# A change to a kernel

A Trainium2 kernel in Tile for eight cores. Each change is traced through the code before it is run; then its result is given, and at the end why.

## The inputs

From the reference program:

~~~python
kernel_name = 'mk_adj_preln_d2_adj_r2_d45499'
_drawn_inputs = setup_float32
def setup_float32(seed: int=0):
    np.random.seed(seed)
    _w = jnp.asarray
    def _rec_inputs():
        import jax
        import jax.numpy as jnp
        _gk = jax.random.key(0)
        x = -8.776e-05 + 1 * jax.random.normal(jax.random.fold_in(_gk, 1), (10000, 128), jnp.float32)
        _a = jax.random.bernoulli(jax.random.fold_in(_gk, 2), 0.0016, (10000, 10000))
        _a = jnp.logical_or(_a, jnp.eye(10000, dtype=bool))
        _af = _a.astype(jnp.float32)
        _af = _af * jax.random.uniform(jax.random.fold_in(_gk, 3), (10000, 10000), jnp.float32, 0.05, 1)
        adj = _af
        return (x, adj)
    x, adj = _rec_inputs()
    def _L0_gnn_setup():
        import jax, jax.numpy as jnp
        import numpy as np
        N_USER = 10000
        N_ITEM = 10000
        HID = 128
        key = jax.random.key(0)
        k1, k2, k3, k4, k5, k6, k7 = jax.random.split(key, 7)
        scale = 1.0 / np.sqrt(HID)
        return {'user_feat': jax.random.normal(k1, (N_USER, HID), dtype=jnp.float32), 'item_feat': jax.random.normal(k2, (N_ITEM, HID), dtype=jnp.float32), 'adj': jax.random.uniform(k3, (N_USER, N_ITEM), dtype=jnp.float32), 'W_item': jax.random.uniform(k4, (HID, HID), dtype=jnp.float32, minval=-scale, maxval=scale), 'b_item': jax.random.uniform(k5, (HID,), dtype=jnp.float32, minval=-scale, maxval=scale), 'W_user': jax.random.uniform(k6, (HID, HID), dtype=jnp.float32, minval=-scale, maxval=scale), 'b_user': jax.random.uniform(k7, (HID,), dtype=jnp.float32, minval=-scale, maxval=scale)}
    _L0_gnn_all = _L0_gnn_setup()
    _L0_gnn_in = {k: v for k, v in _L0_gnn_all.items() if k in ('item_feat', 'W_item', 'b_item', 'W_user', 'b_user')}
    del _L0_gnn_all
    def _L1_gnn_setup():
        import jax, jax.numpy as jnp
        import numpy as np
        key = jax.random.key(0)
        k1, k2, k3, k4 = jax.random.split(key, 4)
        N, F_in, F_out = (4096, 128, 128)
        x = jax.random.normal(k1, (N, F_in), dtype=jnp.float32)
        adj = jax.random.uniform(k2, (N, N), dtype=jnp.float32)
        lim = 1.0 / np.sqrt(F_in)
        W = jax.random.uniform(k3, (F_out, F_in), dtype=jnp.float32, minval=-lim, maxval=lim)
        b = jax.random.uniform(k4, (F_out,), dtype=jnp.float32, minval=-lim, maxval=lim)
        return {'x': x, 'adj': adj, 'W': W, 'b': b}
    _L1_gnn_all = _L1_gnn_setup()
    _L1_gnn_in = {k: v for k, v in _L1_gnn_all.items() if k in ('W', 'b')}
    del _L1_gnn_all
    return {'x': x, 'adj': adj, 'L0_gnn_item_feat': _L0_gnn_in['item_feat'], 'L0_gnn_W_item': _L0_gnn_in['W_item'], 'L0_gnn_b_item': _L0_gnn_in['b_item'], 'L0_gnn_W_user': _L0_gnn_in['W_user'], 'L0_gnn_b_user': _L0_gnn_in['b_user'], 'L1_gnn_W': _L1_gnn_in['W'], 'L1_gnn_b': _L1_gnn_in['b']}
def setup_float32(seed=0):
    import zlib
    import numpy as np
    out = dict(_drawn_inputs(seed))
    spreads = {}
    factors = {}
    for name, (base, spread) in spreads.items():
        noise = np.random.default_rng([zlib.crc32(name.encode()), seed]).standard_normal(out[name].shape)
        drawn = base * np.exp(spread * noise) if base else spread * noise
        out[name] = jnp.asarray(drawn.astype(out[name].dtype))
    for name, factor in factors.items():
        out[name] = (out[name] * factor).astype(out[name].dtype)
    return out
def setup_inputs():
    return {k: jnp.asarray(v).astype(jnp.bfloat16) for k, v in setup_float32(0).items()}
~~~

## The kernel

This version passes the check below.

~~~python
import contextlib
from concourse import mybir
from concourse.masks import make_identity
BF16 = mybir.dt.bfloat16
F32 = mybir.dt.float32
U32 = mybir.dt.uint32
ACT = mybir.ActivationFunctionType
ALU = mybir.AluOpType
F = 128
RP = 1250
G = 10
NROW = [128] * 9 + [98]
NK = [8] * 9 + [7]
EPS = 1e-5
GROUPS = [list(range(8))]
BANKS = [[0, 1, 2, 3], [4, 5, 6, 7], [8, 9]]
ORDER = [0, 4, 8, 1, 5, 2, 6, 3, 7, 9]
CHUNKS = [(0, 1), (2, 3), (4,), (5, 6), (7, 8), (9,)]
N_BIG = 23
EARLY = [2, 14, 15, 16, 16, 17, 18, 18, 18, 0]
AHEAD = [0, 4, 4, 4, 4, 0, 0, 0, 0, 0]
HOLD = [0] * 7 + [6, 15, 0]
BEFORE = 17
LAG = [2, 2, 2, 2, 2, 1, 1, 1, 1, 1]
N_SMALL = 14
def input_shard_spec():
    rows = ("core_a", "core_b", "hbm")
    return {"x": (rows, None), "adj": (rows, None)}
def kernel(tc, ins, outs):
    nc = tc.nc
    x, adj, item = ins["x"], ins["adj"], ins["L0_gnn_item_feat"]
    ov = outs[0].rearrange("(r n) f -> r n f", r=8)
    mine = [nc.dram_tensor(f"mine{g}", [16, NK[g] * F], BF16) for g in range(G)]
    mo = [nc.dram_tensor(f"mo{g}", [n, F], BF16) for g, n in enumerate(NROW)]
    with (
        tc.sbuf_pool(name="const", bufs=1) as cp,
        tc.sbuf_pool(name="adjb", bufs=N_BIG) as apb,
        tc.sbuf_pool(name="adjs", bufs=N_SMALL) as aps,
        tc.sbuf_pool(name="stage", bufs=3) as sp,
        tc.sbuf_pool(name="work", bufs=2) as wp,
        tc.psum_pool(name="acc0", bufs=2) as pa0,
        tc.psum_pool(name="acc1", bufs=1) as pa1,
        tc.psum_pool(name="psm", bufs=1) as psm,
    ):
        sup = cp.tile([128, 79, F], BF16, name="sup")
        itm = cp.tile([128, 79, F + 2], BF16, name="itm")
        with contextlib.ExitStack() as es:
            es.enter_context(tc.manual_schedule())
            def load(g, h):
                t = sp.tile([128, 2, 2500], BF16, name="stg")
                base = 128 * g + 64 * h
                n = min(64, RP - base)
                if n == 64:
                    av = adj[base:base + 64, :].rearrange("(b r) (q c) -> q r b c", b=2, q=4)
                    for b in (((0,), (1,)) if (g, h) == (0, 0) else ((0, 1),)):
                        for q in range(4):
                            nc.sync.dma_start(out=t[32 * q:32 * q + 32, b[0]:b[-1] + 1, :],
                                              in_=av[q][:, b[0]:b[-1] + 1, :])
                else:
                    nc.gpsimd.memset(t[:, 1, :].bitcast(U32), 0)
                    av = adj[base:base + 32, :].rearrange("r (q c) -> q r c", q=4)
                    aw = adj[base + 32:base + n, :].rearrange("r (q c) -> q r c", q=4)
                    for q in range(4):
                        nc.sync.dma_start(out=t[32 * q:32 * q + n - 32, 1, :], in_=aw[q])
                    for q in range(4):
                        nc.sync.dma_start(out=t[32 * q:32 * q + 32, 0, :], in_=av[q])
                return t
            def new_tiles():
                return [(apb if len(c) > 1 else aps).tile([128, 4 * len(c), 128], U32,
                                                          name="adjB" if len(c) > 1 else "adjS") for c in CHUNKS]
            def flip(t, tiles, j, h, b, n):
                m = 64 * h + 32 * b
                c = CHUNKS[j]
                off = 64 * c[0]
                u = t[:, b:b + n, :].bitcast(U32).rearrange("p b (s u) -> p b s u", s=2)
                if j in (2, 5):
                    w = 4 if j == 2 else 3
                    nc.vector.transpose(
                        tiles[j][:, 0:w, m:m + 32 * n].rearrange("p t (b m) -> p b t m", b=n),
                        u[:, :, :, off:off + 16 * w].rearrange("p b s (c t) -> p b t s c", t=w))
                    if j == 5:
                        nc.vector.transpose(
                            tiles[5][:, 3, :].bitcast(BF16)[:, m:m + 32 * n].rearrange("p (b m) -> p b m", b=n),
                            t[:, b:b + n, :].rearrange("p b (s v) -> p b s v", s=2)[:, :, :, 1234:1250])
                else:
                    for i in range(n):
                        nc.vector.transpose(
                            tiles[j][:, :, m + 32 * i:m + 32 * i + 32],
                            u[:, i, :, off:off + 128].rearrange("p s (g c t) -> p g t s c", g=2, c=16, t=4))
            def lhs(tiles, k):
                if k == 78:
                    return tiles[5][:, 3, :].bitcast(BF16)[:, 0:128]
                c, i = k // 8, k % 8
                j = next(j for j, cc_ in enumerate(CHUNKS) if c in cc_)
                b = 4 * (c - CHUNKS[j][0]) + i // 2
                return tiles[j][:, b, :].bitcast(BF16).rearrange("p (m e) -> p m e", e=2)[:, :, i % 2]
            def slots(cols):
                return [k for c in cols for k in range(8 * c, 8 * c + NK[c])]
            adjT = {}
            st0 = [load(0, 0), load(0, 1)]
            iv = item.rearrange("(r o) f -> r o f", r=8)
            def load_item(g, eng):
                k = 8 if g < 9 else 6
                eng.dma_start(
                    out=sup[:, 8 * g:8 * g + k, :],
                    in_=iv[:, 128 * g:128 * g + 16 * k, :].rearrange("r (c k) f -> r c (k f)", k=k))
            xt = cp.tile([128, G, F], BF16, name="xt")
            nc.vector.memset(xt[:, 9, :], 0.0)
            nc.scalar.dma_start(out=xt[:, 0:9, :], in_=x[0:1152, :].rearrange("(g p) f -> p g f", p=128))
            nc.scalar.dma_start(out=xt[0:98, 9, :], in_=x[1152:1250, :])
            ident = cp.tile([128, 128], BF16, name="ident")
            make_identity(nc, ident[:])
            ones = cp.tile([128, 128], BF16, name="ones")
            nc.gpsimd.memset(ones[:], 1.0 / 128)
            epst = cp.tile([128, 1], F32, name="epst")
            nc.gpsimd.memset(epst[:], EPS)
            wld, bias = {}, {}
            def load_w(wn):
                wld[wn] = cp.tile([128, 128], BF16, name=f"ld{wn}")
                nc.gpsimd.dma_start(out=wld[wn][:], in_=ins[wn][:, :])
            def load_b(bn):
                t = cp.tile([128, F], BF16, name=f"B{bn}")
                nc.gpsimd.dma_start(out=t[:], in_=ins[bn].rearrange("(o f) -> o f", o=1)[:, :].to_broadcast([128, F]))
                bias[bn] = t
            for wn in ("L0_gnn_W_user", "L0_gnn_W_item", "L1_gnn_W"):
                load_w(wn)
            load_b("L0_gnn_b_user")
            for g in range(4):
                load_item(g, nc.gpsimd)
            for g in range(4, G):
                load_item(g, nc.sync)
            nc.sync.dma_start(out=sup[:, 78, :], in_=iv[:, 1234:1250, :])
            for bn in ("L0_gnn_b_item", "L1_gnn_b"):
                load_b(bn)
            zero = cp.tile([128, 512], BF16, name="zero")
            nc.gpsimd.memset(zero[:], 0.0)
            nc.gpsimd.dma_start(out=mine[9][:, :], in_=zero[0:112, 0:128])
            def transposed(src, dst):
                pt = psm.tile([128, 128], BF16, name="ptr")
                nc.tensor.transpose(pt[:], src, ident[:])
                nc.scalar.copy(dst, pt[:])
            wT = {}
            for wn in wld:
                wT[wn] = cp.tile([128, 128], BF16, name=f"T{wn}")
                transposed(wld[wn][:], wT[wn][:])
            acc1 = [pa1.tile([128, len(b), F], F32, name=f"accb{i}") for i, b in enumerate(BANKS)]
            slot = {g: (acc1[i], j) for i, b in enumerate(BANKS) for j, g in enumerate(b)}
            for i, b in enumerate(BANKS):
                nc.tensor.matmul(acc1[i][:].rearrange("p j f -> p (j f)"), zero[:, 0:128], zero[:, 0:128 * len(b)],
                                 start=True, stop=True, skip_group_check=True)
            nc.vector.memset(itm[:, 0:78, F:F + 2], 1.0)
            tiles = new_tiles()
            adjT[0] = tiles
            def copy_item(g):
                k = 8 if g < 9 else 6
                nc.vector.tensor_copy(itm[:, 8 * g:8 * g + k, 0:F], sup[:, 8 * g:8 * g + k, :])
            mv0 = cp.tile([128, G, 2], F32, name="mv0")
            rs0 = cp.tile([128, G], F32, name="rs0")
            nm0 = cp.tile([128, G], F32, name="nm0")
            def stats(lo, hi):
                for g in range(lo, hi):
                    st = wp.tile([128, 6], F32, name="bst")
                    nc.vector.bn_stats(st[:], xt[:, g, :])
                    nc.vector.bn_aggr(mv0[:, g, :], st[:])
            stats(0, G)
            nc.scalar.activation(rs0[:], mv0[:, :, 1], ACT.Sqrt, bias=epst[:])
            def flips(bs, js):
                for b in bs:
                    for j in js:
                        flip(st0[b // 2], tiles, j, b // 2, b % 2, 1)
            flips((0,), range(6))
            nc.vector.reciprocal(rs0[:], rs0[:])
            nc.vector.scalar_tensor_tensor(nm0[:], mv0[:, :, 0], -1.0, rs0[:], ALU.mult, ALU.mult)
            flips((1,), range(6))
            copy_item(0)
            copy_item(1)
            flips((2, 3), range(6))
            for g in range(2, 8):
                copy_item(g)
            copy_item(8)
            copy_item(9)
            valid = cp.tile([128, 1], F32, name="valid")
            nc.vector.tensor_reduce(valid[:], ident[:].rearrange("p (a b) -> p a b", b=16)[:, :, 14:16],
                                    mybir.AxisListType.XY, ALU.add)
            nc.vector.tensor_scalar(itm[:, 78, 0:F], sup[:, 78, :], valid[:], None, ALU.mult)
            nc.vector.tensor_copy(itm[:, 78, F:F + 1], valid[:])
            def layer0_mm(g, acc, cols):
                for k in slots(cols):
                    nc.tensor.matmul(acc[:], lhs(adjT[g], k), itm[:, k, 0:F + 1], start=(k == 0), stop=(k == 78))
            done = set()
            def layer1(r, c):
                bank, j = slot[r]
                done.add((r, c))
                for k in slots([c]):
                    nc.tensor.matmul(bank[:, j, :], lhs(adjT[r], k), sup[:, k, :],
                                     start=False, stop=(k == 78), skip_group_check=True)
            xs = cp.tile([128, G, F], F32, name="xs")
            dis = cp.tile([128, G], F32, name="dis")
            def warm(n):
                for _ in range(n):
                    nc.tensor.matmul(acc1[1][:].rearrange("p j f -> p (j f)"), zero[:, 0:128], zero[:, :],
                                     start=False, stop=False, skip_group_check=True)
            user = cp.tile([128, G, F], BF16, name="user")
            def user_act(lo, hi):
                for g in range(lo, hi):
                    nc.scalar.activation(user[:, g, :], xt[:, g, :], ACT.Relu, bias=nm0[:, g:g + 1], scale=rs0[:, g:g + 1])
            def user_mm(lo, hi):
                n = hi - lo
                pt = psm.tile([128, 4, 128], BF16, name="ptr")
                for i in range(n):
                    nc.tensor.transpose(pt[:, i, :], user[:, lo + i, :], ident[:])
                t = wp.tile([128, 4, 128], BF16, name="hTu", bufs=1)
                nc.scalar.copy(t[:, 0:n, :], pt[:, 0:n, :])
                warm(4)
                pu = psm.tile([128, 4, F], F32, name="ps")
                for i in range(n):
                    nc.tensor.matmul(pu[:, i, :], ones[:], bias["L0_gnn_b_user"][:], start=True, stop=False)
                    nc.tensor.matmul(pu[:, i, :], t[:, i, :], wT["L0_gnn_W_user"][:], start=False, stop=True)
                nc.scalar.copy(user[:, lo:hi, :], pu[:, 0:n, :])
            user_act(0, G)
            warm(6)
            for lo in (0, 4, 8):
                user_mm(lo, min(lo + 4, G))
            def self_loop(g, sd):
                bank, j = slot[g]
                nc.tensor.matmul(bank[:, j, :], ident[:], sd[:], start=False, stop=False, skip_group_check=True)
            pend = []
            def take(seq, n):
                for _ in range(min(n, len(seq))):
                    f, a = seq.pop(0)
                    f(*a)
            exchange = contextlib.ExitStack()
            cc = exchange.enter_context(tc.collective(replica_groups=GROUPS, shared_outs=[sup[:]], sems=G))
            last = None
            for g in range(G):
                fl = []
                if g == 0:
                    acc = pa0.tile([128, F + 1], F32, name="acc")
                    layer0_mm(0, acc, range(G))
                else:
                    acc = nxt
                    layer0_mm(g, acc, range(AHEAD[g - 1], G))
                if g + 1 < G:
                    nxt = pa0.tile([128, F + 1], F32, name="acc")
                if g + 1 < G:
                    s0, s1 = last or (load(g + 1, 0), load(g + 1, 1))
                    adjT[g + 1] = nt = new_tiles()
                    fl = [(flip, (s0, nt, j, 0, b, 1)) for j in (0, 1, 3, 4) for b in (0, 1)]
                    fl += [(flip, (s0, nt, j, 0, 0, 2)) for j in (2, 5)]
                    fl += [(flip, (s1, nt, j, 1, b, 1)) for j in (0, 1) for b in (0, 1)]
                    fl += [(flip, (s1, nt, 2, 1, 0, 2))]
                    fl += [(flip, (s1, nt, j, 1, b, 1)) for j in (3, 4) for b in (0, 1)]
                    fl += [(flip, (s1, nt, 5, 1, 0, 2))]
                todo = [(layer1, (r, c)) for c in range(G) for r in range(G)
                        if (r, c) not in done and max(r, c + LAG[g]) <= g]
                if g == 9:
                    todo = sorted(todo, key=lambda p: ORDER.index(p[1][0]))[0:BEFORE]
                ag = wp.tile([128, F], BF16, name="ag")
                nc.scalar.copy(ag[:], acc[:, 0:F])
                rsum = wp.tile([128, 1], F32, name="rsum")
                nc.scalar.copy(rsum[:], acc[:, F:F + 1])
                dg = wp.tile([128, 128], BF16, name="dg")
                nc.scalar.activation(dg[:], ident[:], ACT.Copy, scale=rsum[:])
                if g == 7:
                    last = (load(9, 0), load(9, 1))
                take(pend, 1)
                take(todo, 1)
                agT = wp.tile([128, 128], BF16, name="agT")
                transposed(ag[:], agT[:])
                take(todo, 1)
                py = psm.tile([128, F], F32, name="py")
                nc.tensor.matmul(py[:], ident[:], user[:, g, :], start=True, stop=False)
                nc.tensor.matmul(py[:], dg[:], bias["L0_gnn_b_item"][:], start=False, stop=False)
                nc.tensor.matmul(py[:], agT[:], wT["L0_gnn_W_item"][:], start=False, stop=True)
                take(todo, 1)
                take(fl, EARLY[g])
                x1 = xs[:, g, :]
                nc.vector.scalar_tensor_tensor(x1, py[:], 0.0, xt[:, g, :], ALU.max, ALU.add)
                isz = wp.tile([128, 1], F32, name="isz")
                nc.vector.tensor_scalar(isz[:], rsum[:], -1.0, None, ALU.is_equal)
                st = wp.tile([128, 6], F32, name="bst")
                nc.vector.bn_stats(st[:], x1)
                sq = wp.tile([128, 2], F32, name="sq")
                nc.vector.scalar_tensor_tensor(sq[:, 0:1], rsum[:], 1.0, isz[:], ALU.add, ALU.add)
                mv = wp.tile([128, 2], F32, name="bmv")
                nc.vector.bn_aggr(mv[:], st[:])
                nc.vector.tensor_scalar(sq[:, 1:2], mv[:, 1:2], EPS, None, ALU.add)
                rt = wp.tile([128, 2], F32, name="rt")
                nc.scalar.activation(rt[:], sq[:], ACT.Sqrt)
                take(fl, 1)
                ri = wp.tile([128, 2], F32, name="ri")
                nc.vector.reciprocal(ri[:], rt[:])
                nm = wp.tile([128, 1], F32, name="nm")
                nc.vector.scalar_tensor_tensor(nm[:], mv[:, 0:1], -1.0, ri[:, 1:2], ALU.mult, ALU.mult)
                nc.vector.scalar_tensor_tensor(dis[:, g:g + 1], isz[:], 0.0, ri[:, 0:1], ALU.is_equal, ALU.mult)
                hr = wp.tile([128, F], BF16, name="hr")
                nc.scalar.activation(hr[:], x1, ACT.Relu, bias=nm[:], scale=ri[:, 1:2])
                take(todo, min(5, len(todo) - 1))
                if g == 0:
                    warm(9)
                layer0_mm(g + 1, nxt, range(AHEAD[g]))
                hT = wp.tile([128, 128], BF16, name="hT")
                transposed(hr[:], hT[:])
                if todo:
                    take(todo, 1)
                ps = psm.tile([128, F], F32, name="ps")
                nc.tensor.matmul(ps[:], ones[:], bias["L1_gnn_b"][:], start=True, stop=False)
                nc.tensor.matmul(ps[:], hT[:], wT["L1_gnn_W"][:], start=False, stop=True)
                if g == 0:
                    warm(10)
                sd = wp.tile([128, F], BF16, name="sd")
                nc.scalar.activation(sd[:], ps[:], ACT.Copy, scale=dis[:, g:g + 1])
                pend = [(self_loop, (g, sd))]
                if g < 9:
                    nc.gpsimd.dma_start(out=mine[g][:, :].rearrange("c (k f) -> (c k) f", k=8), in_=sd[:])
                else:
                    nc.gpsimd.dma_start(out=mine[g][:, 0:6 * F].rearrange("c (k f) -> c k f", k=6), in_=sd[0:96, :])
                    nc.gpsimd.dma_start(out=mine[g][14:16, 6 * F:7 * F], in_=sd[96:98, :])
                dst = sup[:, 8 * g:8 * g + NK[g], :].rearrange("p k f -> p (k f)")
                inc = cc.remote_dma_broadcast_einops(dst, mine[g][:, :], remote_sem=cc.sems[g],
                                                     repeat="R c f -> S (R c) f")
                cc.wait_inc(cc.sems[g], inc, acquire=[dst])
                take(fl, 99)
                take(todo, len(todo) - HOLD[g])
            take(pend, 1)
            exchange.close()
            co = es.enter_context(tc.collective(replica_groups=GROUPS, shared_outs=[itm[:]], sems=G, stream="out"))
            for r in ORDER:
                for c in range(G):
                    if (r, c) not in done:
                        layer1(r, c)
                bank, j = slot[r]
                n = NROW[r]
                fo = xt[:, r, :]
                nc.vector.scalar_tensor_tensor(fo, bank[:, j, :], dis[:, r:r + 1], xs[:, r, :], ALU.mult, ALU.add)
                nc.scalar.dma_start(out=mo[r][:, :], in_=xt[0:n, r, :])
                e = 8 if n == 128 else 7
                box = itm[:, :, :].rearrange("p k f -> p (k f)")[0:8 * n // e, 1024 * r:1024 * r + e * F]
                inc = co.remote_dma_broadcast_einops(
                    box, mo[r][:, :].rearrange("(c e) f -> c (e f)", e=e),
                    remote_sem=co.sems[r], repeat="R c f -> S (R c) f")
                co.wait_inc(co.sems[r], inc, acquire=[box])
                nc.sync.dma_start(
                    out=ov[:, 128 * r:128 * r + n, :].rearrange("r (c e) f -> r c (e f)", e=e), in_=box)
~~~

## The check

Each version is built for the chip and then run in the instruction-level simulator with its race detector on. The run must end, and the outputs must be finite and agree with the reference within bounds. A version can fail by a data race, a semaphore race, a deadlock, NaN or inf, wrong values, a read of memory that it has not written, or a refusal by the build. The simulator fills memory that was never written with NaN and refuses most reads of bytes that still belong to an earlier tile. Tile gives a tile its slot at its first write; tiles of one tag take their slots in the order in which the code first writes them, while other ready work may be reordered; a deadlock over slots is found when the kernel is built.

## Change 1, to the kernel above

~~~diff
--- before.py
+++ after.py
@@ -17,9 +17,10 @@
 ORDER = [0, 4, 8, 1, 5, 2, 6, 3, 7, 9]
 CHUNKS = [(0, 1), (2, 3), (4,), (5, 6), (7, 8), (9,)]
 N_BIG = 23
-EARLY = [2, 14, 15, 16, 16, 17, 18, 18, 18, 0]
-AHEAD = [0, 4, 4, 4, 4, 0, 0, 0, 0, 0]
-HOLD = [0] * 7 + [6, 15, 0]
+EARLY = [2, 14, 15, 16, 16, 17, 18, 18, 14, 0]
+AHEAD = [0, 4, 4, 4, 4, 4, 0, 0, 10, 0]
+FILL = [1] * 8 + [0, 1]
+HOLD = [0] * 7 + [6, 99, 0]
 BEFORE = 17
 LAG = [2, 2, 2, 2, 2, 1, 1, 1, 1, 1]
 N_SMALL = 14
@@ -264,15 +265,15 @@
                 if g == 7:
                     last = (load(9, 0), load(9, 1))
                 take(pend, 1)
-                take(todo, 1)
+                take(todo, FILL[g])
                 agT = wp.tile([128, 128], BF16, name="agT")
                 transposed(ag[:], agT[:])
-                take(todo, 1)
+                take(todo, FILL[g])
                 py = psm.tile([128, F], F32, name="py")
                 nc.tensor.matmul(py[:], ident[:], user[:, g, :], start=True, stop=False)
                 nc.tensor.matmul(py[:], dg[:], bias["L0_gnn_b_item"][:], start=False, stop=False)
                 nc.tensor.matmul(py[:], agT[:], wT["L0_gnn_W_item"][:], start=False, stop=True)
-                take(todo, 1)
+                take(todo, FILL[g])
                 take(fl, EARLY[g])
                 x1 = xs[:, g, :]
                 nc.vector.scalar_tensor_tensor(x1, py[:], 0.0, xt[:, g, :], ALU.max, ALU.add)
@@ -295,14 +296,14 @@
                 nc.vector.scalar_tensor_tensor(dis[:, g:g + 1], isz[:], 0.0, ri[:, 0:1], ALU.is_equal, ALU.mult)
                 hr = wp.tile([128, F], BF16, name="hr")
                 nc.scalar.activation(hr[:], x1, ACT.Relu, bias=nm[:], scale=ri[:, 1:2])
-                take(todo, min(5, len(todo) - 1))
+                take(todo, min(5 * FILL[g], len(todo) - 1))
                 if g == 0:
                     warm(9)
                 layer0_mm(g + 1, nxt, range(AHEAD[g]))
                 hT = wp.tile([128, 128], BF16, name="hT")
                 transposed(hr[:], hT[:])
                 if todo:
-                    take(todo, 1)
+                    take(todo, FILL[g])
                 ps = psm.tile([128, F], F32, name="ps")
                 nc.tensor.matmul(ps[:], ones[:], bias["L1_gnn_b"][:], start=True, stop=False)
                 nc.tensor.matmul(ps[:], hT[:], wT["L1_gnn_W"][:], start=False, stop=True)
@@ -321,7 +322,7 @@
                                                      repeat="R c f -> S (R c) f")
                 cc.wait_inc(cc.sems[g], inc, acquire=[dst])
                 take(fl, 99)
-                take(todo, len(todo) - HOLD[g])
+                take(todo, max(0, len(todo) - HOLD[g]))
             take(pend, 1)
             exchange.close()
             co = es.enter_context(tc.collective(replica_groups=GROUPS, shared_outs=[itm[:]], sems=G, stream="out"))
@@ -333,12 +334,17 @@
                 n = NROW[r]
                 fo = xt[:, r, :]
                 nc.vector.scalar_tensor_tensor(fo, bank[:, j, :], dis[:, r:r + 1], xs[:, r, :], ALU.mult, ALU.add)
+                flat = itm[:, :, :].rearrange("p k f -> p (k f)")
+                if r == ORDER[-1]:
+                    box = flat[0:n, 1024 * r:1024 * r + 8 * F].rearrange("p (r f) -> p r f", r=8)
+                    inc = co.remote_dma_broadcast_einops(box, xt[0:n, r, :], remote_sem=co.sems[r],
+                                                         repeat="R p f -> S p R f")
+                    co.wait_inc(co.sems[r], inc, acquire=[box])
+                    nc.sync.dma_start(out=ov[:, 128 * r:128 * r + n, :].rearrange("r p f -> p r f"), in_=box)
+                    continue
                 nc.scalar.dma_start(out=mo[r][:, :], in_=xt[0:n, r, :])
-                e = 8 if n == 128 else 7
-                box = itm[:, :, :].rearrange("p k f -> p (k f)")[0:8 * n // e, 1024 * r:1024 * r + e * F]
-                inc = co.remote_dma_broadcast_einops(
-                    box, mo[r][:, :].rearrange("(c e) f -> c (e f)", e=e),
-                    remote_sem=co.sems[r], repeat="R c f -> S (R c) f")
+                box = flat[:, 1024 * r:1024 * r + 8 * F]
+                inc = co.remote_dma_broadcast_einops(box, mo[r][:, :].rearrange("(c e) f -> c (e f)", e=8),
+                                                     remote_sem=co.sems[r], repeat="R c f -> S (R c) f")
                 co.wait_inc(co.sems[r], inc, acquire=[box])
-                nc.sync.dma_start(
-                    out=ov[:, 128 * r:128 * r + n, :].rearrange("r (c e) f -> r c (e f)", e=e), in_=box)
+                nc.sync.dma_start(out=ov[:, 128 * r:128 * r + n, :].rearrange("r (c e) f -> r c (e f)", e=8), in_=box)
~~~

### Trace

1. Hunks, in order.
   - Constants: `EARLY[8]` 18 to 14. `AHEAD[5]` 0 to 4, `AHEAD[8]` 0 to 10. New `FILL = [1]*8 + [0, 1]`. `HOLD[8]` 15 to 99. These touch the order of `layer1`, `flip` and `layer0_mm` on tags `adjB` (23 slots), `adjS` (14 slots), `acc` (2 PSUM buffers) and `stg` (3).
   - Three `take(todo, 1)` become `take(todo, FILL[g])` around the `agT` and `py` work.
   - `min(5, ...)` becomes `min(5 * FILL[g], ...)`, and the take after `hT` becomes `FILL[g]`.
   - The final take gets `max(0, ...)`.
   - Output tail: r = 9 is sent from `xt` into `box` [98, 8, 128]; the others use `flat[:, 1024r:1024r+1024]` with e = 8. Semaphores `co.sems[r]`, shared buffer `itm`.

2. The length of `fl`. From s0: j in (0, 1, 3, 4) with two b gives 8, then j = 2 and 5 give 2 more, so 10. From s1: j = 0, 1 give 4 (total 14), j = 2 gives 1 (15), j = 3, 4 give 4 (19), j = 5 gives 1 (20). Each s1 flip has h = 1, so it writes columns m = 64 to 127 of its tile; the s0 flips write m = 0 to 63.

3. `AHEAD[5] = 4`. At g = 5 the takes are `take(fl, EARLY[g])` = 17 and `take(fl, 1)`, 18 in all. `layer0_mm(6, nxt, range(4))` reads chunks 0 to 3, which lie in tiles j = 0 and 1. Those are complete after flip 14. At g = 6, `layer0_mm(6, acc, range(4, 10))` continues with start false at k = 32 and stop at k = 78. All 79 slots are covered once, and the reads follow their writes.

4. Does the same hold at g = 8 with `AHEAD[8] = 10`? The takes before the call are `take(fl, EARLY[8])` = 14 and `take(fl, 1)`, which make 15. No other line between there and `layer0_mm(g + 1, nxt, range(AHEAD[g]))` takes from `fl`; the line just before it takes from `todo`. The remaining five flips (s1 for j = 3 with b = 0 and 1, j = 4 with b = 0 and 1, and j = 5) are issued only by `take(fl, 99)`, after the broadcast of `mine[8]`.

5. What does that call read? `slots(range(10))` is k = 0 to 78. For c = 5, k = 40: `lhs` finds j = 3, since `CHUNKS[3] = (5, 6)`, and returns `tiles[3][:, 0, :]` viewed as bf16, all 128 m. Only m = 0 to 63 have been written by then. The same holds for c = 6 (j = 3), c = 7 and 8 (j = 4) and c = 9 (j = 5, k = 72 to 78). For c = 0 to 4 the tiles are complete, flip 15 having closed j = 2.

6. Could a dependency still put those flips first? Dependencies follow the traced accesses. The matmul is traced before the flips, so the later transposes into m = 64 to 127 are write-after-read against it and are held behind it, not the other way round. Nothing produces the missing half beforehand.

7. What bytes lie there? The tiles of row block 9 are big tiles 36 to 39 of 40 with 23 slots, and small tiles 18 and 19 of 20 with 14 slots, so every one lands in a slot that an earlier tile used. The half not yet rewritten therefore belongs to an earlier row block's tile, which the simulator refuses to read. Row block 9 has n = 34 rows in its second half, and its zero fill is in the `stg` tile, not in these tiles, so it does not supply the bytes.

8. Does a slot deadlock come earlier, in the build? With 40 big tiles and 23 slots, 17 must be free for row block 9. At the end of g = 7, with `HOLD[7] = 6`, the pending work is in c order and its last five are (3..7, 6). So for r = 0 to 7 columns 0 to 5 are done, and column 6 for r = 0, 1 and 2. Freed: j = 0 gives 8, j = 1 gives 8, j = 3 gives r = 0, 1 and 2, total 19. Since 19 is at least 17, the first writes at g = 8 get slots without any `layer1` of that trip. Small tiles need 6 freed and chunk 4 gives 8. The margin is two big slots; it suffices if any free slot may be taken. The original already needs that: tile 15 is read by `layer1(3, 8)`, traced only at g = 9 or later, so a strict rotation would have stopped it.

9. `FILL[8] = 0`. `take(todo, 0)` does nothing, and `min(0, len(todo) - 1)` is 0 or -1, for which `range` is empty. `max(0, len(todo) - 99)` is 0, so the work stays out of `done`. At g = 9 it re-enters `todo`, 17 are taken, and the rest run in the final loop by `(r, c) not in done`. No contribution is lost.

10. g = 9: `layer0_mm(9, acc, range(10, 10))` is empty, with start and stop both issued at g = 8 on the same `nxt`. `acc` has two buffers for row blocks 8 and 9; this closes.

11. Output tail. For r < 9, n = 128 gave e = 8 and 128 partitions already, so the box is unchanged. For r = 9 the box spans columns 9216 to 10239 of 79 * 130 = 10270, on 98 partitions, clear of r = 8 ending at 9215. `xt[0:98, 9, :]` is written by the preceding Vector instruction `fo`. `ov[:, 1152:1250, :]` viewed as p r f is [98, 8, 128], matching the box. How `remote_dma_broadcast_einops` takes an SBUF source is not printed. The increment goes to `co.sems[9]`, used once.

12. Weighing. The slot count and the tail show no earlier fault in the printed lines. The read in steps 4 to 7 is fixed by issue order: 15 of 20 flips precede matmuls that need all 20. It is independent of timing, so on every schedule the simulator should meet a read of half tiles still holding another tile's bytes, before any wrong value reaches an output. The forecast is a refused stale read at g = 8, chunk 5.

Verdict before the run: it reads memory that it has not written, or goes out of bounds (chance of passing: 3 in 100).

### Result

The version read memory that it had not written, or went out of bounds.

~~~text
concourse.bass_interp.WorkerFailure: Worker process crashed during simulation: 1 (exit code 1), 2 (exit code 1), 3 (exit code 1), 4 (exit code 1), 5 (exit code 1), 6 (exit code 1), 7 (exit code 1), 8 (exit code 1)
Worker 1 raised RuntimeError: Attempt to read data for sbuf tensor adjB_2194 (id: 231) accessed memory that's potentially conflicting with
- adjB_1691 (line 70, id: 185)
(The other workers' errors are in this exception's `raised`, and on stderr.)
~~~

## Trying a fix

Steps 4 to 7 found it: the message has tile adjB_2194 read while its bytes may still be adjB_1691's. A repair must put the last five flips before `layer0_mm(9, nxt, range(10))`; placed just ahead of that call, they leave `EARLY[8]` and `AHEAD[8]` as the change wants.

~~~diff
--- before.py
+++ after.py
@@ -300,4 +300,6 @@
                 if g == 0:
                     warm(9)
+                if AHEAD[g] == G:
+                    take(fl, 99)
                 layer0_mm(g + 1, nxt, range(AHEAD[g]))
                 hT = wp.tile([128, 128], BF16, name="hT")
~~~

At g = 8, 14 + 1 + 5 = 20 flips now precede the 79 matmuls of row block 9, so both halves of every tile are written. All six tiles get their first write in the first ten flips, so the moved five ask for no new slot, and they read `stg` tiles loaded at g = 7. The remaining risk is the output tail, never reached in the failed run: the SBUF-sourced broadcast with its `S p R f` layout. Chance of passing: 85 in 100.

The patched version was refused by the build.

~~~text
(StreamTranspose: I-234)Source Kernel "test_kernel:timed_kernel"File "kernel.py",line 88 [INTERNAL_ERROR] [NCC_IXCG824] StreamTranspose src pattern num_elem must be 1 - Please open a support ticket at https:/issues/new. You may also be able to obtain more information using the 'XLA_IR_DEBUG' and 'XLA_HLO_DEBUG' environment variables.
~~~

### A second try, on top of the first

The refusal names no stale read and neither confirms nor refutes the first cause; the added lines are not at line 88. That line is the last `nc.vector.transpose(` of `flip`, for j = 0, 1, 3, 4. Its source `p g t s c` has four free dimensions, 2, 4, 2 and 16, which do not merge: their steps are 64, 1, 625 and 4 words. The message omits which `num_elem` must be 1; likely it is the fourth. The same line stands in the passing version, so no printed line explains why it is refused only now. The `p b t s c` source for j = 2 and 5 has the same form when n = 2. A repair must give both at most three: one transpose per g, and one per b.

~~~diff
--- before.py
+++ after.py
@@ -77,7 +77,8 @@
                 if j in (2, 5):
                     w = 4 if j == 2 else 3
-                    nc.vector.transpose(
-                        tiles[j][:, 0:w, m:m + 32 * n].rearrange("p t (b m) -> p b t m", b=n),
-                        u[:, :, :, off:off + 16 * w].rearrange("p b s (c t) -> p b t s c", t=w))
+                    for i in range(n):
+                        nc.vector.transpose(
+                            tiles[j][:, 0:w, m + 32 * i:m + 32 * i + 32],
+                            u[:, i, :, off:off + 16 * w].rearrange("p s (c t) -> p t s c", t=w))
                     if j == 5:
                         nc.vector.transpose(
@@ -86,7 +87,8 @@
                 else:
                     for i in range(n):
-                        nc.vector.transpose(
-                            tiles[j][:, :, m + 32 * i:m + 32 * i + 32],
-                            u[:, i, :, off:off + 128].rearrange("p s (g c t) -> p g t s c", g=2, c=16, t=4))
+                        for g in range(2):
+                            nc.vector.transpose(
+                                tiles[j][:, 4 * g:4 * g + 4, m + 32 * i:m + 32 * i + 32],
+                                u[:, i, :, off + 64 * g:off + 64 * g + 64].rearrange("p s (c t) -> p t s c", t=4))
             def lhs(tiles, k):
                 if k == 78:
~~~

Each source becomes t, s, c, with 4 or 3, 2 and 16 elements. The halves g = 0 and 1 fill t-blocks 0 to 3 and 4 to 7 from columns 64 apart, so the same words reach the same places. Entries of `fl` and the order of first writes stay as they were, so slots are untouched. The risks are that the limit is stricter than three dimensions, or that its trigger lies outside the printed code. Chance of passing: 57 in 100.

The patched version passed the check.

The patched version passed, not run on a chip. All 20 flips precede row block 9's matmuls, which cures the stale read. Given up: the last five flips running behind those matmuls, and single transposes for g = 0, 1 and for n = 2. That the fourth dimension drew the refusal is a guess: the passing first kernel has that same source. "A repair must give both at most three" is unproven; neither split ran alone. The first try's "must put the last five flips before" the whole call asks too much: only the matmuls of chunks 5 to 9 need them, since flip 15 completes chunks 0 to 4.

## Why change 1 failed

The rule that decides it comes from the check: a matmul's read may not touch bytes that still belong to an earlier tile, so every half of a tile must be rewritten before a matmul reads all 128 columns. In the first kernel `AHEAD[8] = 0` kept these reads after `take(fl, 99)`.

For the refusal no rule is established beyond its own words, that a source pattern's `num_elem` must be 1. The transposes at that line are the same in the first kernel, which passed, so why they were refused once stays open. The run shows only that the shorter patterns build.

A chip would be harmed (not run): by the code, matmuls traced before the flips multiply stale adjacency values into row block 9's sum.

The trace in hindsight. The forecast was right, and by the true cause. Steps 2, 4 and 5 decided it: 20 flips, 15 issued, all chunks read. Step 7 foretold slots that still hold an earlier tile's bytes, and the message reports one. Its tile count recounts: 40 big, 20 small, row block 9 on big tiles 36 to 39.

Step 8's remark about the original recounts too: row block 3's big tiles are 12 to 15, and tile 15 holds chunks 7 and 8. `LAG[8] = 1`, the same in both versions, makes column 7 the limit at g = 8, so `layer1(3, 8)` is traced at g = 9 or later. Tile 38 would reuse 15 under strict rotation and is first written in g = 8, so the inference stands.

Step 8's free choice of slots is thereby inferred, not printed; the failing run reached the simulator, so no slot deadlock stopped it. Step 11 left the SBUF-source send undecided; the failing run does not settle it, but the patched version keeps those lines and passed. The trace did not foresee the refusal at line 88, which the change does not touch.

To carry over. When work is moved ahead of a partial fill of its input tiles, count the producing calls issued by that line and compare them with every chunk the moved reads cover, in both halves of each tile.
